# A change to a kernel

A Trainium2 kernel in raw Bass. Each change is traced through the code before it is run; then its result is given, and at the end why.

## The inputs

The reference program's inputs, by name, type and shape:

~~~text
x: float32 [4, 256, 128]
ctx_1024: float32 [4, 512, 128]
L0_attn_Wq: float32 [128, 128]
L0_attn_bq: float32 [128]
L0_attn_Wk: float32 [128, 128]
L0_attn_bk: float32 [128]
L0_attn_Wv: float32 [128, 128]
L0_attn_bv: float32 [128]
L0_attn_Wo: float32 [128, 128]
L0_attn_bo: float32 [128]
L0_xattn_Wq: float32 [128, 128]
L0_xattn_bq: float32 [128]
L0_xattn_Wk: float32 [128, 128]
L0_xattn_bk: float32 [128]
L0_xattn_Wv: float32 [128, 128]
L0_xattn_bv: float32 [128]
L0_ffn_Wr: float32 [8, 128]
L0_ffn_br: float32 [8]
L0_ffn_W1: float32 [8, 512, 128]
L0_ffn_b1: float32 [8, 512]
L0_ffn_W2: float32 [8, 128, 512]
L0_ffn_b2: float32 [8, 128]
~~~

## The kernel

This version passes the check below. Parts that the changes do not touch are left out, as marked.

~~~python
from contextlib import ExitStack
import concourse.bass as bass
from concourse import mybir
F32 = mybir.dt.float32
BF16 = mybir.dt.bfloat16
I32 = mybir.dt.int32
U32 = mybir.dt.uint32
ALU = mybir.AluOpType
ACT = mybir.ActivationFunctionType
AX = mybir.AxisListType
P = 128
B, S, D = 4, 256, 128
NT = S // P
TILES = B * NT
H = 16
DK = D // H
SK = 512
KT = SK // P
# ... lines 19 to 25 stand in the diff
REGION = B * S + P
ROWS = E * REGION + P
LATE = S // P + 1
XW = D + 4
NOBODY = 1 << 20
FT = (B * S - E) // P + E
FT_OFTEN = FT - 2
EBITS, EWORD = 3, 8
RBITS, RWORD = 7, 3
FTE = -(-FT // EWORD) * EWORD
FTR = -(-FT // RWORD) * RWORD
FTP = max(FTE, FTR)
assert E <= 1 << EBITS and ROWS // P <= 1 << RBITS
# ... lines 39 to 58 stand in the diff
         ("warm", -1, 6), ("norm2", -1, 0), ("x2t", -1, 0), ("warm", -1, 2), ("route", -1, 0),
         ("rank", -1, 0), ("warm", -1, 18)]
def schedule():
    out = list(START)
    for r in range(B):
        out += [(kind, r + rel, u) for kind, rel, u in ROUND if 0 <= r + rel < B and (r > 0 or rel >= 0)]
    return out + [(kind, B + rel, u) for kind, rel, u in CHAIN]
def expert_schedule(first, past):
    out = [("gather", first, 0)]
    for i in range(first, past + 1):
        out += [("gather", i + 1, 0), ("up", i, 0), ("down", i - 1, 0)]
    return [p for p in out if first <= p[1] < past]
USES = {"proj": "mm", "ctx": "mm", "max": "s", "shift": "m", "exp": "s", "back": "m", "out": "m",
        "x1t": "m", "q2": "m", "relu": "s", "cross": "m", "x2t": "m", "route": "m", "rank": "m",
        "gather": "m", "up": "s", "down": "m"}
def slots(order):
    at = {"s": 0, "m": 0}
    out = {}
    for piece in order:
        for j, ring in enumerate(USES.get(piece[0], "")):
            out[(*piece, j)] = (at[ring] % 2, at[ring] // 2)
            at[ring] += 1
    return out
def decoder_kernel(nc, xtok, xT, ctxT, wts, cols, rows, w1T, w2T, b1c, b2r, tables, out):
    order = schedule()
    spans = [(0, FT_OFTEN), (FT_OFTEN, FT)]
    place = slots(order + expert_schedule(*spans[0]) + expert_schedule(*spans[1]))
    norm_at = {p: n + 1 for n, p in enumerate(q for q in order if q[0] in ("out", "cross"))}
    norms = len(norm_at)
# ... lines 88 to 94 stand in the diff
            return ctx.enter_context(nc.sbuf_tensor(name, shape, dt))
        def psum(name, cols_):
            return ctx.enter_context(nc.psum_tensor(name, [P, cols_], F32))
        def sem(name):
            return ctx.enter_context(nc.semaphore(name))
        w_sb = sb("w_sb", [P, 7 * D + E])
        cols_sb = sb("cols_sb", [P, 5])
        rows_sb = sb("rows_sb", [P, 2 * D + E])
        xT_sb = sb("xT_sb", [P, B * S])
        x_sb = sb("x_sb", [P, TILES, D])
        ctxT_sb = sb("ctxT_sb", [P, B * SK])
        w2_sb = sb("w2_sb", [P, E, FC, D])
        b1_sb = sb("b1_sb", [P, E * FC])
        b2_sb = sb("b2_sb", [P, E, D])
        tab_sb = sb("tab_sb", [P, NTAB])
        def W(i):
            return w_sb[:, i * D:(i + 1) * D] if i < WR else w_sb[:, WR * D:WR * D + E]
        def R(i):
            return rows_sb[:, i * D:(i + 1) * D] if i < BR else rows_sb[:, BR * D:BR * D + E]
        ident = sb("ident", [P, P])
        identb = sb("identb", [P, P], BF16)
        maskb = sb("maskb", [P, 4, P], BF16)
        before = sb("before", [P, P], BF16)
# ... lines 118 to 124 stand in the diff
        fills = tab_sb[0:1, S + 2 * E:S + 3 * E]
        lower = tab_sb[0:1, S + 3 * E:S + 3 * E + E * E].rearrange("p (a b) -> p a b", a=E)
# ... lines 127 to 137 stand in the diff
        es = sb("es", [P, EBUF, 1024])
        osb = sb("osb", [P, 4, S])
        rden = sb("rden", [P, NT, H])
        attn = sb("attn", [P, NT, D])
        attnT = sb("attnT", [P, S])
# ... lines 143 to 147 left out
        x1 = sb("x1", [P, TILES, D])
        x1T = sb("x1T", [P, S])
        q2T = sb("q2T", [P, S])
        k2T = sb("k2T", [P, KBUF, SK])
        v2 = sb("v2", [P, KBUF, KT, D])
        sc2 = sb("sc2", [P, KT, S])
        x2 = sb("x2", [P, TILES, XW])
# ... lines 155 to 158 left out
        hotb = sb("hotb", [P, TILES, E], BF16)
        slotf = sb("slotf", [P, NT])
        regionb = sb("regionb", [1, E], BF16)
        slot32 = sb("slot32", [P, TILES], I32)
# ... lines 163 to 176 left out
        room = es[:, :, :].rearrange("p k n -> p (k n)")
# ... lines 178 to 186 left out
        token_room = qx[:, :, :, :].rearrange("p b h t -> p (b h t)").bitcast(F32)
# ... lines 188 to 197 left out
        s_full = [sem(f"s_full{i}") for i in range(2)]
        s_free = [sem(f"s_free{i}") for i in range(2)]
        m_full = [sem(f"m_full{i}") for i in range(2)]
        m_free = [sem(f"m_free{i}") for i in range(2)]
# ... lines 202 to 225 stand in the diff
        pv_done = sem("pv_done")
        osb_ready = sem("osb_ready")
        turned = sem("turned")
        attn_ready = sem("attn_ready")
# ... lines 230 to 237 left out
        ld_b2 = sem("ld_b2")
        ld_tab = sem("ld_tab")
# ... lines 240 to 246 left out
        block = ctx.enter_context(nc.Block())
        def filled(eng, name, piece, j=0):
            slot, n = place[(*piece, j)]
            eng.wait_ge(ring[name][1][slot], n + 1)
            return ring[name][0][slot], ring[name][2][slot]
        def taken(eng, name, piece, j=0):
            slot, n = place[(*piece, j)]
            eng.wait_ge(ring[name][2][slot], n + 1)
        def vacant(pe, name, piece, j=0):
            slot, n = place[(*piece, j)]
            if n:
                pe.wait_ge(ring[name][2][slot], n)
            return ring[name][0][slot], ring[name][1][slot]
# ... lines 260 to 262 left out
                    for i in range(per_word)]
        def tile_experts(eng):
            return [e for k in range(FTE // EWORD) for e in word_values(eng, eword32, k, EBITS, EWORD, E - 1)]
        def tile_count(eng):
# ... lines 267 to 300 stand in the diff
                    sp.dma_start(w2_sb[:, e, :, :].rearrange("p c d -> p (c d)"), w2T[:, e * FC * D:(e + 1) * FC * D])\
                        .then_inc(ld_ffn, 16)
                if kind == "rank" and b == B - 2:
                    sp.wait_ge(ends_ready, 1)
                    for e in range(E):
                        row = sp.value_load(end32[0:1, e:e + 1], min_val=0, max_val=(E - 1) * REGION + (B - 1) * S)
                        sp.dma_start(sorted_dram[bass.ds(row, LATE * P), :].rearrange("(n p) w -> p n w", p=P),
                                     blank[:, :].unsqueeze(1).to_broadcast([P, LATE, XW])).then_inc(blanked, 16)
                if kind == "shift":
# ... lines 310 to 323 stand in the diff
                if i == len(experts):
                    experts.extend(word_values(sp, eword32, i // EWORD, EBITS, EWORD, E - 1))
                if i >= WBUF:
                    filled(sp, "s", ("up", i - WBUF, 0))
                sp.dma_start(w1_t[i % WBUF].rearrange("p (a f) -> p a f", a=1),
                             w1T.rearrange("p (e f) -> p e f", e=E)[:, bass.ds(experts[i], 1), :])\
                             .then_inc(w1_full[i % WBUF], 16)
            def load_tokens(i):
                if i == len(blocks):
                    blocks.extend(word_values(sp, rword32, i // RWORD, RBITS, RWORD, E * REGION // P))
                if i == 0:
                    sp.wait_ge(placed, 16 * TILES)
                sp.dma_start(xt[i], sorted_dram[bass.ds(blocks[i] * P, P), :]).then_inc(xt_full[i], 16)
            for i in range(2):
                load_w1(i)
            sp.wait_ge(table_ready, 2)
# ... lines 340 to 342 left out
                    load_w1(i + 2)
            with sp.If(tile_count(sp) > FT_OFTEN):
                for i in range(FT_OFTEN, FT):
                    load_w1(i)
# ... lines 347 to 353 stand in the diff
                ins.then_inc(signal, 1)
                pool.wait_ge(signal, signals[signal.name])
            own(pool.memset(ident[:, :], 0.0))
            own(pool.memset(maskb[:, :, :], 0.0))
            own(pool.affine_select(out=ident[:, :], in_=ident[:, :], compare_op=ALU.not_equal, fill=1.0, base=0,
                                   pattern=[[-1, P]], channel_multiplier=1))
# ... lines 360 to 387 stand in the diff
                    own(pool.tensor_tensor(rstd[:, k, :], var[:, k, :], mhalf[:, 0:NT], ALU.pow), rstd_ready)
                if kind == "rank":
                    if b == B - 1:
                        pool.wait_ge(blanked, 16 * (E + 1))
# ... lines 392 to 395 left out
            def write_tile(i):
                pool.wait_ge(yo_ready, i + 1)
                pool.indirect_dma_start(out=out, out_offset=bass.IndirectOffsetOnAxis(
                    ap=xt[i][:, D:D + 1].bitcast(I32), axis=0), in_=yo[i], in_offset=None,
                    bounds_check=B * S - 1, oob_is_err=False).then_inc(done, 16)
# ... lines 401 to 404 left out
            pool.wait_ge(table_ready, 1)
            count = tile_count(pool)
            write_tiles(*spans[0])
            with pool.If(count > FT_OFTEN):
# ... lines 409 to 433 stand in the diff
                        act.wait_ge(pv_done, 4 * (b - KBUF + 1))
                    act.activation(vx[:, b % KBUF, :, :, 0:DK].rearrange("p t h d -> p (t h) d"),
                                   vp[:, 0:NT * D].rearrange("p (t h d) -> p (t h) d", t=NT, h=H), ACT.Copy)\
                                   .then_inc(free, 1)
                if kind == "ctx":
                    k2, free = filled(act, "m", piece, 0)
                    if b >= KBUF:
                        filled(act, "s", ("relu", b - KBUF, 0))
                    act.activation(k2T[:, b % KBUF, :], k2[:, :], ACT.Identity, bias=cols_sb[:, XBK:XBK + 1])\
                        .then_inc(free, 1)
                if kind == "shift":
                    mt, _f = filled(act, "m", piece)
                    if b >= 2:
                        act.wait_ge(shifted[b - 2][u], 32)
                    act.activation(mshift[:, b % 2, u, 0, :], mt[0:H, 0:P], ACT.Copy, scale=-1.0).then_inc(mhi_ready, 1)
                if kind == "exp":
                    sc, free = filled(act, "s", piece)
                    k = NU * b + u
# ... lines 452 to 458 stand in the diff
                        act.wait_ge(turned, b)
                    act.activation(osb[:, 0:2, :], ps_o[:, 0:512].rearrange("p (g q) -> p g q", g=2), ACT.Copy)
                    act.activation(osb[:, 2:4, :], ps_o[:, 512:1024].rearrange("p (g q) -> p g q", g=2),
                                   ACT.Copy).then_inc(osb_ready, 1)
                if kind == "back":
                    at, free = filled(act, "m", piece)
                    act.activation(attnT[:, :], at[:, 0:S], ACT.Identity, bias=cols_sb[:, BV:BV + 1]).then_inc(free, 1)
                if kind == "x1t":
                    at, free = filled(act, "m", piece)
                    act.activation(x1T[:, :], at[:, 0:S], ACT.Copy).then_inc(free, 1)
                if kind == "q2":
                    at, free = filled(act, "m", piece)
                    act.activation(q2T[:, :], at[:, 0:S], ACT.Identity, bias=cols_sb[:, XBQ:XBQ + 1]).then_inc(free, 1)
                if kind == "relu":
                    at, free = filled(act, "s", piece)
                    act.activation(sc2[:, :, :], at[:, :].rearrange("p (k q) -> p k q", k=KT), ACT.Relu)\
                        .then_inc(free, 1)
                if kind == "x2t":
                    at, free = filled(act, "m", piece)
                    act.activation(x2T[:, :], at[:, 0:S], ACT.Copy).then_inc(free, 1)
# ... lines 479 to 486 left out
            def tiles(first, past):
                for piece in expert_schedule(first, past):
# ... lines 489 to 491 left out
                    if kind == "gather":
                        at, free = filled(act, "m", piece)
                        if i >= 2:
                            filled(act, "s", ("up", i - 2, 0))
                        act.activation(xsT[i % 2], at[:, 0:P], ACT.Copy).then_inc(free, 1)
                    if kind == "up":
                        at, free = filled(act, "s", piece)
                        if i >= 2:
                            filled(act, "m", ("down", i - 2, 0))
                        for c in range(FC):
                            ins = act.activation(hT[i % 2][:, c * P:(c + 1) * P], at[:, c * P:(c + 1) * P], ACT.Relu,
                                                 bias=b1_sb[:, bass.ds(experts[i] * FC + c, 1)])
                        ins.then_inc(free, 1)
                for i in range(past - 3, past):
                    if i >= first:
                        deviation(i)
            tiles(*spans[0])
            with act.If(count > FT_OFTEN):
# ... lines 510 to 516 stand in the diff
            for piece in order:
# ... lines 518 to 528 stand in the diff
                    mm.then_inc(full, 1)
                if kind == "ctx":
                    pe.wait_ge(ld_ctx[2 * b // B], 16)
                    pe.wait_ge(ld_w, 16)
                    cT = ctxT_sb[:, b * SK:(b + 1) * SK]
                    k2, full = vacant(pe, "m", piece, 0)
                    pe.matmul(k2[:, :], W(XK), cT, start=True, stop=True).then_inc(full, 1)
                    v, full = vacant(pe, "m", piece, 1)
# ... lines 537 to 548 stand in the diff
                    hs = 512 // keys
                    for bank in range(2):
                        o = sc[:, bank * 512:(bank + 1) * 512].rearrange("p (h k) -> p h k", h=hs)
                        pe.matmul(o[:, :, t * P:keys], identb[:, :], maskb[:, 0:hs, :], start=True, stop=False,
# ... lines 553 to 559 stand in the diff
                    pe.wait_ge(attn_ready, B)
                    keep_warm(u)
                if kind == "shift":
                    for last in (NU // 2 * (u + 1) - 2, NU // 2 * (u + 1) - 1):
                        taken(pe, "s", ("max", b, last))
                    mt, full = vacant(pe, "m", piece)
                    pe.transpose(mt[0:H, 0:P], mx[:, b % 2, u * H // 2:(u + 1) * H // 2, :].rearrange("p h t -> p (h t)"),
                                 ident[:, :]).then_inc(full, 1)
# ... lines 568 to 580 stand in the diff
                    if u == 0:
                        taken(pe, "m", ("proj", b, 0), 1)
                        if b:
                            pe.wait_ge(attn_ready, b)
                    for kt in range(NT):
                        for j in range(4):
                            h = 4 * u + j
                            k, at = where(kt, h)
                            qs = S - kt * P
                            mm = pe.matmul(ps_o[VW * j:VW * (j + 1), u * S + kt * P:(u + 1) * S], vx[:, b % KBUF, kt, h, :],
                                           es[:, (NU * b + k) % EBUF, at:at + qs], start=(kt == 0), stop=(kt == 1))
                    mm.then_inc(pv_done, 1)
                if kind == "turn":
                    pe.wait_ge(osb_ready, b + 1)
                    for t in range(NT):
                        for g in range(4):
                            mm = pe.transpose(ps_o[:, t * 512 + g * P:t * 512 + (g + 1) * P],
                                              osb[:, g, t * P:(t + 1) * P], ident[:, :])
                    mm.then_inc(turned, 1)
                if kind == "back":
                    pe.wait_ge(attn_ready, b + 1)
                    at, full = vacant(pe, "m", piece)
                    for t in range(NT):
                        mm = pe.transpose(at[:, t * P:(t + 1) * P], attn[:, t, :], ident[:, :])
                    mm.then_inc(full, 1)
                if kind == "out":
                    taken(pe, "m", ("back", b, 0))
                    y, full = vacant(pe, "m", piece)
                    for t in range(NT):
                        mm = pe.matmul(y[:, t * D:(t + 1) * D], attnT[:, t * P:(t + 1) * P], W(WO), start=True, stop=True)
                    mm.then_inc(full, 1)
                if kind == "x1t":
                    pe.wait_ge(x1_ready, b + 1)
                    at, full = vacant(pe, "m", piece)
                    for t in range(NT):
                        mm = pe.transpose(at[:, t * P:(t + 1) * P], x1[:, b * NT + t, :], ident[:, :])
                    mm.then_inc(full, 1)
                if kind == "q2":
                    taken(pe, "m", ("x1t", b, 0))
                    at, full = vacant(pe, "m", piece)
                    pe.matmul(at[:, 0:S], W(XQ), x1T[:, :], start=True, stop=True).then_inc(full, 1)
                if kind == "relu":
                    taken(pe, "m", ("q2", b, 0))
                    taken(pe, "m", ("ctx", b, 0))
                    at, full = vacant(pe, "s", piece)
# ... lines 626 to 628 left out
                    mm.then_inc(full, 1)
                if kind == "cross":
# ... lines 631 to 637 left out
                    mm.then_inc(full, 1)
                if kind == "x2t":
# ... lines 640 to 643 left out
                    mm.then_inc(full, 1)
                if kind == "route":
# ... lines 646 to 650 left out
                    mm.then_inc(full, 1)
                if kind == "rank":
                    pe.wait_ge(hot_ready, b + 1)
                    if b == 0:
                        pe.wait_ge(consts, 2)
# ... lines 656 to 664 left out
                    mm.then_inc(full, 1)
# ... lines 666 to 670 left out
            def tiles(first, past):
                for piece in expert_schedule(first, past):
                    kind, i, _u = piece
                    if kind == "gather":
                        pe.wait_ge(xt_full[i], 16)
                        at, full = vacant(pe, "m", piece)
                        pe.transpose(at[:, 0:P], xt[i][:, 0:D], ident[:, :]).then_inc(full, 1)
                    if kind == "up":
                        pe.wait_ge(w1_full[i % WBUF], 16 * (i // WBUF + 1))
                        taken(pe, "m", ("gather", i, 0))
                        at, full = vacant(pe, "s", piece)
                        for c in range(FC):
                            mm = pe.matmul(at[:, c * P:(c + 1) * P], w1_t[i % WBUF][:, c * P:(c + 1) * P], xsT[i % 2],
                                           start=True, stop=True)
                        mm.then_inc(full, 1)
                    if kind == "down":
                        taken(pe, "s", ("up", i, 0))
                        at, full = vacant(pe, "m", piece)
                        w2 = w2_sb[:, bass.ds(experts[i], 1), :, :].rearrange("p a c d -> p (a c) d")
                        for c in range(FC):
                            mm = pe.matmul(at[:, 0:D], hT[i % 2][:, c * P:(c + 1) * P], w2[:, c, :],
                                           start=(c == 0), stop=(c == FC - 1))
                        mm.then_inc(full, 1)
# ... lines 694 to 697 left out
        def _(v):
            link = [0]
            def mark(ins):
                link[0] += 1
                ins.then_inc(dve, 1)
                return link[0]
            def own(ins):
                v.wait_ge(dve, mark(ins))
            def variance(k):
                for t in range(NT):
                    ins = v.bn_stats(stats[:, t, :], z[k][:, t, :])
                own(ins)
                for t in range(NT):
                    ins = v.bn_aggr(mv[:, k, t, :], stats[:, t, :])
                own(ins)
                v.tensor_scalar(var[:, k, :], mv[:, k, :, 1], EPS, None, ALU.add).then_inc(var_ready, 1)
            def normalise(k, dst, ready):
                for t in range(NT):
# ... lines 716 to 740 stand in the diff
                    if b >= KBUF:
                        filled(v, "m", ("cross", b - KBUF, 0))
                    v.tensor_tensor(v2[:, b % KBUF, :, :], vp[:, :].rearrange("p (k d) -> p k d", k=KT),
                                    R(XBV).unsqueeze(1).to_broadcast([P, KT, D]), ALU.add).then_inc(free, 1)
                if kind == "max":
                    sc, free = filled(v, "s", piece)
                    t, h0, n = max_unit(u)
                    if u == 0 and b >= 2:
                        filled(v, "m", ("shift", b - 2, 1))
                    v.tensor_reduce(mx[:, b % 2, h0:h0 + n, t], sc[:, :].rearrange("p (h k) -> p h k", h=n), AX.X,
                                    ALU.max).then_inc(free, 1)
                if kind == "shift":
                    mt, free = filled(v, "m", piece)
                    v.wait_ge(mhi_ready, 2 * b + u + 1)
                    v.scalar_tensor_tensor(out=mshift[:, b % 2, u, 1, :], in0=mt[0:H, 0:P], scalar=-1.0,
# ... lines 756 to 762 stand in the diff
                    e = es[:, (NU * b + u) % EBUF, :].rearrange("p (h q) -> p h q", h=nh)
                    v.scalar_tensor_tensor(out=e, in0=e, scalar=CEIL, in1=decay[:, 0:qs].unsqueeze(1).to_broadcast([P, nh, qs]),
                                           op0=ALU.min, op1=ALU.mult).then_inc(p_ready, 1)
                if kind == "turn":
                    v.wait_ge(turned, b + 1)
                    o = ps_o[:, :].rearrange("p (t h w) -> p t h w", t=NT, h=H)
                    if b:
                        filled(v, "m", ("back", b - 1, 0))
                    for t in range(NT):
                        ins = v.reciprocal(rden[:, t, :], o[:, t, :, DK])
                    own(ins)
                    for t in range(NT):
                        ins = v.tensor_tensor(attn[:, t, :].rearrange("p (h d) -> p h d", h=H), o[:, t, :, 0:DK],
                                              rden[:, t, :].unsqueeze(2).to_broadcast([P, H, DK]), ALU.mult)
                        if t == 0:
                            own(ins)
                    ins.then_inc(attn_ready, 1)
                if kind == "out":
                    y, free = filled(v, "m", piece)
                    v.wait_ge(residual_ready, 1)
                    if b:
                        v.wait_ge(x1_ready, b)
                    ins = v.tensor_tensor(z[0][:, :, :], y[:, 0:NT * D].rearrange("p (t d) -> p t d", t=NT),
                                          x_sb[:, b * NT:(b + 1) * NT, :], ALU.add)
                    ins.then_inc(free, 1)
                    taken(v, "m", piece)
# ... lines 789 to 792 left out
                if kind == "cross":
                    y, free = filled(v, "m", piece)
# ... lines 795 to 797 left out
                    ins = v.tensor_tensor(z[1][:, :, :], y[:, 0:NT * D].rearrange("p (t d) -> p t d", t=NT),
                                          x1[:, b * NT:(b + 1) * NT, :], ALU.add)
                    ins.then_inc(free, 1)
# ... lines 801 to 805 left out
                if kind == "route":
# ... lines 807 to 809 left out
                    v.tensor_tensor(lg[:, :, :], at[:, 0:NT * E].rearrange("p (t e) -> p t e", t=NT),
                                    R(BR).unsqueeze(1).to_broadcast([P, NT, E]), ALU.add).then_inc(free, 1)
# ... lines 812 to 821 left out
                if kind == "rank":
# ... lines 823 to 830 left out
                    v.tensor_copy(total[:, :], at[0:1, NT * E:(NT + 1) * E]).then_inc(free, 1)
# ... lines 832 to 854 left out
            v.wait_ge(ld_b2, 16)
# ... lines 856 to 866 left out
            def tiles(first, past):
                own(residual(first))
                for piece in expert_schedule(first, past):
                    kind, i, _u = piece
                    if kind == "down":
                        at, free = filled(v, "m", piece)
                        k = i % ZBUF
                        v.tensor_tensor(zt[k], at[:, 0:D], xres[i % 2], ALU.add).then_inc(free, 1)
# ... lines 875 to 877 left out
                        v.tensor_scalar(vart[:, k:k + 1], mvt[:, k, 1:2], EPS, None, ALU.add).then_inc(vart_ready, 1)
# ... lines 879 to 888 left out
NTAB = S + 3 * E + E * E + FTP * E + 2 * FTP
# ... lines 890 to 898 left out
    half, k = divmod(u, NU // 2)
# ... lines 900 to 904 left out
def kernel(**inputs):
# ... lines 906 to 925 left out
    for name, v in arrays.items():
        arrays[name] = np.ascontiguousarray(v)
        args.append(nc.dram_tensor(name, v.shape, mybir.dt.from_np(v.dtype), kind="ExternalInput").ap())
    args.append(nc.dram_tensor("out", (B * S, D), F32, kind="ExternalOutput").ap())
# ... lines 930 to 932 left out
~~~

## The check

Each version is built for the chip and then run in the instruction-level simulator with its race detector on. The run must end, and the outputs must be finite and agree with the reference within bounds. A version can fail by a data race, a semaphore race, a deadlock, NaN or inf, wrong values, a read of memory that it has not written, or a refusal by the build. The simulator fills memory that was never written with NaN and refuses most reads of bytes that still belong to an earlier tile.

## Change 1, to the kernel above

~~~diff
--- before.py
+++ after.py
@@ -19,7 +19,7 @@
 E, FF = 8, 512
 FC = FF // P
 PARTS = 3
-MROW = 96
+PAIRS = PARTS * PARTS * DK
 VW = 32
 EPS = 1e-5
 DECAY = 0.25
@@ -39,20 +39,21 @@
 WBUF = 6
 ZBUF = 4
 ONES2 = 0x3F803F80
+TCOLS = S + 2 * E
 SHUT = -1e30
 CEIL = 1e30
 UNITS = [(0, 0, 4), (0, 4, 4), (1, 0, 8), (0, 8, 4), (0, 12, 4), (1, 8, 8)]
 NU = len(UNITS)
 KBUF = 3
 EBUF = 7
-START = [("proj", 0, 0), ("proj", 1, 0), ("ctx", 0, 0), ("ctx", 1, 0), ("max", 0, 0), ("max", 0, 1),
-         ("max", 0, 2), ("max", 0, 3), ("max", 0, 4), ("max", 0, 5), ("shift", 0, 0), ("shift", 0, 1)]
+START = [("proj", 0, 0), ("proj", 1, 0), ("rouse", 0, 8), ("max", 0, 0), ("max", 0, 1), ("max", 0, 2),
+         ("max", 0, 3), ("shift", 0, 0), ("max", 0, 4), ("max", 0, 5), ("shift", 0, 1)]
 ROUND = [("pv", -1, 2), ("max", 1, 0), ("pv", -1, 3), ("evac", -1, 0), ("max", 1, 1), ("x2t", -2, 0),
          ("max", 1, 2), ("turn", -1, 0), ("exp", 0, 0), ("exp", 0, 1), ("back", -1, 0), ("out", -1, 0),
          ("exp", 0, 2), ("norm1", -1, 0), ("proj", 2, 0), ("route", -2, 0), ("exp", 0, 3), ("exp", 0, 4),
          ("x1t", -1, 0), ("exp", 0, 5), ("max", 1, 3), ("q2", -1, 0), ("pv", 0, 0), ("relu", -1, 0),
          ("pv", 0, 1), ("rank", -2, 0), ("shift", 1, 0), ("max", 1, 4), ("max", 1, 5), ("cross", -1, 0),
-         ("ctx", 2, 0), ("shift", 1, 1), ("norm2", -1, 0)]
+         ("ctx", 0, 0), ("shift", 1, 1), ("norm2", -1, 0)]
 CHAIN = [("pv", -1, 2), ("pv", -1, 3), ("evac", -1, 0), ("turn", -1, 0), ("back", -1, 0), ("out", -1, 0),
          ("x2t", -2, 0), ("warm", -1, 8), ("norm1", -1, 0), ("route", -2, 0), ("x1t", -1, 0),
          ("warm", -1, 2), ("q2", -1, 0), ("rank", -2, 0), ("warm", -1, 1), ("relu", -1, 0), ("cross", -1, 0),
@@ -88,7 +89,7 @@
     WQ, WK, WV, WO, XQ, XK, XV, WR = range(8)
     BQ, BK, XBQ, XBK, BV = range(5)
     BO, XBV, BR = range(3)
-    parts_dram = nc.dram_tensor("parts_dram", [B, 1 + PARTS, D, PARTS * S], BF16, kind="Internal").ap()
+    parts_dram = nc.dram_tensor("parts_dram", [B, 2, PARTS, DK, H, S], BF16, kind="Internal").ap()
     sorted_dram = nc.dram_tensor("sorted_dram", [ROWS, XW], F32, kind="Internal").ap()
     with ExitStack() as ctx:
         def sb(name, shape, dt=F32):
@@ -118,7 +119,7 @@
         onesb = sb("onesb", [P, P], BF16)
         blank = sb("blank", [P, XW])
         mhalf = sb("mhalf", [P, NT])
-        bq_scaled = sb("bq_scaled", [P, 1])
+        ones = sb("ones", [2, S], BF16)
         decay = tab_sb[:, 0:S]
         rank8 = tab_sb[:, S:S + E]
         region = tab_sb[:, S + E:S + 2 * E]
@@ -127,11 +128,10 @@
         number = tab_sb[0:1, S + 3 * E + E * E:S + 3 * E + E * E + FTP * E].rearrange("p (i e) -> p i e", e=E)
         eplace = tab_sb[0:1, NTAB - 2 * FTP:NTAB - FTP]
         rplace = tab_sb[0:1, NTAB - FTP:NTAB]
-        qk32 = sb("qk32", [P, 2, 2, S])
-        rest = sb("rest", [P, 2, 2, S])
-        parts = sb("parts", [P, 2, 2 * PARTS - 1, 2, S], BF16)
-        qx = sb("qx", [P, KBUF, H, S], BF16)
-        kx = sb("kx", [P, KBUF, H, S], BF16)
+        rest = sb("rest", [P, 2, S])
+        parts = sb("parts", [P, 2, 2, PARTS, S], BF16)
+        qx = sb("qx", [P, B, H, S], BF16)
+        kx = sb("kx", [P, B, H, S], BF16)
         vx = sb("vx", [P, KBUF, NT, H, VW])
         mx = sb("mx", [P, 2, H, NT])
         mshift = sb("mshift", [H, 2, 2, 2, P], BF16)
@@ -202,24 +202,27 @@
         ring = {"s": (ps_s, s_full, s_free), "m": (ps_m, m_full, m_free)}
         ld_w = sem("ld_w")
         ld_rows = sem("ld_rows")
+        ld_qk = sem("ld_qk")
         ld_x0 = sem("ld_x0")
+        ld_cols = sem("ld_cols")
+        ld_wv = sem("ld_wv")
         ld_xT = sem("ld_xT")
         ld_x = sem("ld_x")
         ld_ctx = [sem(f"ld_ctx{i}") for i in range(2)]
         ld_ffn = sem("ld_ffn")
-        stored = [[sem(f"stored{b}_{k}") for k in range(1 + PARTS)] for b in range(B)]
-        spread = [sem(f"spread{b}") for b in range(B)]
+        stored = [[sem(f"stored{b}_{w}") for w in range(2)] for b in range(B)]
+        spread = [[sem(f"spread{b}_{half}") for half in range(2 if b == 0 else 1)] for b in range(B)]
         shifted = [[sem(f"shifted{b}_{u}") for u in range(2)] for b in range(B)]
         pool_done = sem("pool_done")
         consts = sem("consts")
-        zeroed = sem("zeroed")
+        ones_ready = sem("ones_ready")
+        ones_rows = sem("ones_rows")
         residual_ready = sem("residual_ready")
         dve = sem("dve")
         var_ready = sem("var_ready")
         rstd_ready = sem("rstd_ready")
         vx_ready = sem("vx_ready")
         first_part = sem("first_part")
-        bq_ready = sem("bq_ready")
         parts_ready = sem("parts_ready")
         mhi_ready = sem("mhi_ready")
         p_ready = sem("p_ready")
@@ -267,34 +270,52 @@
             return eng.value_load(ntiles32[0:1, 0:1], min_val=0, max_val=FT)
         @block.sync
         def _(sp):
-            sp.dma_start(w_sb[:, 0:3 * D], wts[:, 0:3 * D]).then_inc(ld_x0, 16)
-            sp.dma_start(xT_sb[:, 0:S], xT[:, 0:S]).then_inc(ld_x0, 16)
-            sp.dma_start(cols_sb[:, :], cols).then_inc(ld_x0, 16)
-            sp.dma_start(xT_sb[:, S:], xT[:, S:]).then_inc(ld_xT, 16)
-            sp.dma_start(w_sb[:, 3 * D:], wts[:, 3 * D:]).then_inc(ld_w, 16)
-            half = B * SK // 2
-            sp.dma_start(ctxT_sb[:, 0:half], ctxT[:, 0:half]).then_inc(ld_ctx[0], 16)
+            sp.dma_start(w_sb[:, 0:2 * D], wts[:, 0:2 * D]).then_inc(ld_qk, 16)
+            sp.dma_start(w_sb[:, 2 * D:3 * D], wts[:, 2 * D:3 * D]).then_inc(ld_wv, 16)
+            sp.dma_start(xT_sb[:, S:2 * S], xT[:, S:2 * S]).then_inc(ld_xT, 16)
+            sp.wait_ge(ones_ready, 1)
+            sp.dma_start(kx[PAIRS:PAIRS + 2, :, :, :].rearrange("o b h t -> o (b h) t"),
+                         ones[:, :].unsqueeze(1).to_broadcast([2, B * H, S])).then_inc(ones_rows, 16)
+            span = B * SK // 2
             for piece in order:
                 kind, b, u = piece
                 if kind == "proj":
-                    for k in range(1 + PARTS):
-                        sp.wait_ge(parts_ready, 3 * b + min(k + 1, 3))
-                        src = parts[:, b % 2, 0:PARTS, 0, :] if k == 0 else parts[:, b % 2, k - 1:k - 1 + PARTS, 1, :]
-                        sp.dma_start(parts_dram[b, k].rearrange("p (i t) -> p i t", i=PARTS), src)\
-                            .then_inc(stored[b][k], 16)
-                    sp.wait_ge(zeroed, min(2 * b + 2, B + KBUF))
-                    if b >= KBUF:
-                        filled(sp, "s", ("exp", b - KBUF, NU - 1))
-                    for x, k, c in [(qx, 0, c) for c in range(PARTS)] + [(kx, 1 + c, c) for c in range(PARTS)]:
-                        sp.wait_ge(stored[b][k], 16)
-                        sp.dma_start(x[c * PARTS * DK:(c + 1) * PARTS * DK, b % KBUF, :, :], parts_dram[b, k].rearrange(
-                            "(h d) (i t) -> (d i) h t", d=DK, i=PARTS)).then_inc(spread[b], 16)
+                    def store(w, i):
+                        sp.dma_start(parts_dram[b, w, i].rearrange("d h t -> h d t"), parts[:, b % 2, w, i, :])\
+                            .then_inc(stored[b][w], 16)
+                    for w in range(2):
+                        sp.wait_ge(first_part, 2 * b + w + 1)
+                        store(w, 0)
+                    for w in range(2):
+                        for i in range(1, PARTS):
+                            sp.wait_ge(parts_ready, 4 * b + 2 * w + i)
+                            store(w, i)
+                    for part in range(2 if b == 0 else 1):
+                        n = H // 2 if b == 0 else H
+                        heads = slice(part * n, (part + 1) * n)
+                        q_rows, k_rows = [parts_dram[b, w, :, :, heads, :].rearrange("i d h t -> i d (h t)") for w in range(2)]
+                        sp.wait_ge(stored[b][0], 16 * PARTS)
+                        for c in range(PARTS):
+                            sp.dma_start(qx[c * PARTS * DK:(c + 1) * PARTS * DK, b, heads, :],
+                                         q_rows[c].unsqueeze(0).to_broadcast([PARTS, DK, n * S])).then_inc(spread[b][part], 16)
+                        sp.wait_ge(stored[b][1], 16 * PARTS)
+                        sp.dma_start(kx[0:PAIRS, b, heads, :], k_rows.rearrange("i d n -> (i d) n").unsqueeze(0)
+                                     .to_broadcast([PARTS, PARTS * DK, n * S])).then_inc(spread[b][part], 16)
                     if b == 0:
-                        sp.dma_start(tab_sb[:, :], tables).then_inc(ld_tab, 16)
+                        sp.dma_start(tab_sb[:, 0:TCOLS], tables[:, 0:TCOLS]).then_inc(ld_tab, 16)
+                        sp.dma_start(tab_sb[0:1, TCOLS:], tables[0:1, TCOLS:]).then_inc(ld_tab, 16)
+                        sp.dma_start(xT_sb[:, 2 * S:], xT[:, 2 * S:]).then_inc(ld_xT, 16)
+                    if b == 1:
+                        sp.dma_start(w_sb[:, 3 * D:], wts[:, 3 * D:]).then_inc(ld_w, 16)
+                        sp.dma_start(ctxT_sb[:, 0:span], ctxT[:, 0:span]).then_inc(ld_ctx[0], 16)
+                        sp.dma_start(x_sb[:, :, :], xtok.rearrange("(n p) d -> p n d", p=P)).then_inc(ld_x, 16)
                     if b == 2:
                         sp.dma_start(b1_sb[:, :], b1c).then_inc(ld_ffn, 16)
                         sp.wait_ge(blank_ready, 1)
                         sp.dma_start(sorted_dram[E * REGION:, :], blank[:, :]).then_inc(blanked, 16)
+                        sp.dma_start(ctxT_sb[:, span:], ctxT[:, span:]).then_inc(ld_ctx[1], 16)
+                        sp.dma_start(b2_sb[:, :, :].rearrange("p e d -> p (e d)"), b2r.partition_broadcast(P))\
+                            .then_inc(ld_b2, 16)
                 if kind == "max" and 0 <= NU * (b - 1) + u < E:
                     e = NU * (b - 1) + u
                     filled(sp, "s", piece)
@@ -310,14 +331,8 @@
                     taken(sp, "m", piece)
                     heads = slice(u * H // 2, (u + 1) * H // 2)
                     for i in range(2):
-                        sp.dma_start(qx[MROW + i:MROW + i + 1, b % KBUF, heads, :].rearrange("o h (t q) -> o (h t) q", t=NT),
+                        sp.dma_start(qx[PAIRS + i:PAIRS + i + 1, b, heads, :].rearrange("o h (t q) -> o (h t) q", t=NT),
                                      mshift[:, b % 2, u, i, :]).then_inc(shifted[b][u], 16)
-                    if b == 0 and u == 0:
-                        sp.dma_start(x_sb[:, :, :], xtok.rearrange("(n p) d -> p n d", p=P)).then_inc(ld_x, 16)
-                    if b == 0 and u == 1:
-                        sp.dma_start(ctxT_sb[:, half:], ctxT[:, half:]).then_inc(ld_ctx[1], 16)
-                        sp.dma_start(b2_sb[:, :, :].rearrange("p e d -> p (e d)"), b2r.partition_broadcast(P))\
-                            .then_inc(ld_b2, 16)
             sp.wait_ge(table_ready, 1)
             experts, blocks = [], []
             def load_w1(i):
@@ -347,7 +362,7 @@
                     load_tokens(i)
         @block.gpsimd
         def _(pool):
-            pool.dma_start(rows_sb[:, :], rows.partition_broadcast(P)).then_inc(ld_rows, 16)
+            pool.dma_start(cols_sb[:, :], cols).then_inc(ld_cols, 16)
             signals = {}
             def own(ins, signal=pool_done):
                 signals[signal.name] = signals.get(signal.name, 0) + 1
@@ -360,28 +375,22 @@
             own(pool.affine_select(out=maskb[:, :, :], in_=maskb[:, :, :], compare_op=ALU.is_ge, fill=SHUT, base=0,
                                    pattern=[[0, 4], [-1, P]], channel_multiplier=1))
             own(pool.tensor_copy(identb[:, :], ident[:, :]), consts)
-            for b in range(KBUF):
-                own(pool.memset(qx[64:P, b, :, :].bitcast(U32), 0), zeroed)
-                own(pool.memset(kx[64:P, b, :, :].bitcast(U32), 0))
-                own(pool.memset(kx[MROW:MROW + 2, b, :, :].bitcast(U32), ONES2), zeroed)
-            pool.wait_ge(ld_x, 16)
-            pool.wait_ge(ld_rows, 16)
-            own(pool.tensor_tensor(x_sb[:, :, :], x_sb[:, :, :],
-                                   R(BO).unsqueeze(1).to_broadcast([P, TILES, D]), ALU.add), residual_ready)
+            pool.dma_start(rows_sb[:, :], rows.partition_broadcast(P)).then_inc(ld_rows, 16)
             own(pool.memset(blank[:, :], 0.0))
             own(pool.memset(blank[:, D:D + 1].bitcast(I32), NOBODY), blank_ready)
             own(pool.memset(mhalf[:, :], -0.5))
             own(pool.memset(x2[:, :, D:XW], 0.0))
             own(pool.iota(x2[:, :, D].bitcast(I32), pattern=[[P, TILES]], base=0, channel_multiplier=1))
             own(pool.memset(onesb[:, :], 1.0))
-            pool.wait_ge(ld_tab, 16)
-            own(pool.tensor_copy(regionb[:, :], region[0:1, :]))
             own(pool.affine_select(out=before[:, :], in_=onesb[:, :], compare_op=ALU.is_gt, fill=0.0, base=0,
-                                   pattern=[[1, P]], channel_multiplier=-1), consts)
+                                   pattern=[[1, P]], channel_multiplier=-1))
+            pool.wait_ge(ld_tab, 32)
+            own(pool.tensor_copy(regionb[:, :], region[0:1, :]), consts)
+            pool.wait_ge(ld_x, 16)
+            pool.wait_ge(ld_rows, 16)
+            own(pool.tensor_tensor(x_sb[:, :, :], x_sb[:, :, :],
+                                   R(BO).unsqueeze(1).to_broadcast([P, TILES, D]), ALU.add), residual_ready)
             for kind, b, u in order:
-                if kind == "exp" and u == NU - 1 and b + KBUF < B:
-                    filled(pool, "s", (kind, b, u))
-                    own(pool.memset(qx[MROW:MROW + 2, b % KBUF, :, :].bitcast(U32), 0), zeroed)
                 if kind in ("out", "cross"):
                     pool.wait_ge(var_ready, norm_at[(kind, b, u)])
                     k = 0 if kind == "out" else 1
@@ -409,25 +418,18 @@
                 write_tiles(*spans[1])
         @block.scalar
         def _(act):
-            act.wait_ge(ld_x0, 48)
-            act.activation(bq_scaled[:, :], cols_sb[:, BQ:BQ + 1], ACT.Copy, scale=float(DK) ** -0.5)\
-                .then_inc(bq_ready, 1)
-            act.wait_ge(bq_ready, 1)
+            act.dma_start(xT_sb[:, 0:S], xT[:, 0:S]).then_inc(ld_x0, 16)
+            act.wait_ge(ld_cols, 16)
             for piece in order:
                 kind, b, u = piece
                 if kind == "proj":
-                    qk, free = filled(act, "m", piece, 0)
                     if b >= 2:
-                        act.wait_ge(parts_ready, 3 * (b - 1))
-                    act.activation(qk32[:, b % 2, 0, :], qk[:, 0:S], ACT.Identity, bias=bq_scaled[:, :],
-                                   scale=float(DK) ** -0.5)
-                    act.activation(qk32[:, b % 2, 1, :], qk[:, S:2 * S], ACT.Identity,
-                                   bias=cols_sb[:, BK:BK + 1]).then_inc(free, 1)
-                    taken(act, "m", piece, 0)
-                    if b >= 2:
-                        for k in range(1 + PARTS):
-                            act.wait_ge(stored[b - 2][k], 16)
-                    act.activation(parts[:, b % 2, 0, :, :], qk32[:, b % 2, :, :], ACT.Copy).then_inc(first_part, 1)
+                        for w in range(2):
+                            act.wait_ge(stored[b - 2][w], 16 * PARTS)
+                    qk, _f = filled(act, "m", piece, 0)
+                    for w in range(2):
+                        act.activation(parts[:, b % 2, w, 0, :], qk[:, w * S:(w + 1) * S], ACT.Identity,
+                                       bias=cols_sb[:, BQ + w:BQ + w + 1]).then_inc(first_part, 1)
                     vp, free = filled(act, "m", piece, 1)
                     act.wait_ge(vx_ready, 1)
                     if b >= KBUF:
@@ -452,7 +454,7 @@
                     if k >= EBUF:
                         ob, ou = divmod(k - EBUF, NU)
                         act.wait_ge(pv_done, 4 * ob + (2 if ou < 3 else 4))
-                    act.activation(es[:, k % EBUF, :], sc[:, :], ACT.Exp).then_inc(free, 1)
+                    act.activation(es[:, k % EBUF, :], sc[:, :], ACT.Exp, scale=float(DK) ** -0.5).then_inc(free, 1)
                 if kind == "evac":
                     act.wait_ge(pv_done, 4 * b + 4)
                     if b:
@@ -510,7 +512,8 @@
                 tiles(*spans[1])
         @block.tensor
         def _(pe):
-            pe.wait_ge(ld_x0, 48)
+            pe.wait_ge(ld_x0, 16)
+            pe.wait_ge(ld_qk, 16)
             def keep_warm(times):
                 for _i in range(times):
                     pe.matmul(ps_o[:, 0:512], identb[:, :], maskb[:, :, :], start=True, stop=True)
@@ -518,11 +521,13 @@
                 kind, b, u = piece
                 if kind == "proj":
                     if b:
-                        pe.wait_ge(ld_xT, 16)
+                        pe.wait_ge(ld_xT, 16 if b == 1 else 32)
                     xTb = xT_sb[:, b * S:(b + 1) * S]
                     qk, full = vacant(pe, "m", piece, 0)
                     pe.matmul(qk[:, 0:S], W(WQ), xTb, start=True, stop=True)
                     pe.matmul(qk[:, S:2 * S], W(WK), xTb, start=True, stop=True).then_inc(full, 1)
+                    if b == 0:
+                        pe.wait_ge(ld_wv, 16)
                     v, full = vacant(pe, "m", piece, 1)
                     for t in range(NT):
                         mm = pe.matmul(v[:, t * D:(t + 1) * D], xTb[:, t * P:(t + 1) * P], W(WV), start=True, stop=True)
@@ -537,12 +542,12 @@
                     for t in range(KT):
                         mm = pe.matmul(v[:, t * D:(t + 1) * D], cT[:, t * P:(t + 1) * P], W(XV), start=True, stop=True)
                     mm.then_inc(full, 1)
+                if kind == "rouse":
+                    pe.wait_ge(consts, 1)
+                    keep_warm(u)
                 if kind == "max":
-                    if u == 0:
-                        pe.wait_ge(spread[b], 16 * 2 * PARTS)
-                        pe.wait_ge(zeroed, min(2 * b + 2, B + KBUF))
-                        if b == 0:
-                            pe.wait_ge(consts, 1)
+                    if u == 0 or b == 0 and u == NU // 2:
+                        pe.wait_ge(spread[b][u // (NU // 2) if b == 0 else 0], 16 * (PARTS + 1))
                     sc, full = vacant(pe, "s", piece)
                     t, h0, _n = max_unit(u)
                     keys = (t + 1) * P
@@ -553,7 +558,7 @@
                                   skip_group_check=True)
                         for j in range(hs):
                             h = h0 + bank * hs + j
-                            mm = pe.matmul(o[:, j, :], qx[:, b % KBUF, h, t * P:(t + 1) * P], kx[:, b % KBUF, h, 0:keys],
+                            mm = pe.matmul(o[:, j, :], qx[0:PAIRS, b, h, t * P:(t + 1) * P], kx[0:PAIRS, b, h, 0:keys],
                                            start=False, stop=(j == hs - 1), skip_group_check=True)
                     mm.then_inc(full, 1)
                 if kind == "warm":
@@ -568,13 +573,15 @@
                 if kind == "exp":
                     if u % (NU // 2) == 0:
                         pe.wait_ge(shifted[b][u // (NU // 2)], 32)
+                        if b == 0 and u == 0:
+                            pe.wait_ge(ones_rows, 16)
                     sc, full = vacant(pe, "s", piece)
                     kt, h0, n = UNITS[u]
                     qs = S - kt * P
                     for j in range(n):
                         h = h0 + j
-                        mm = pe.matmul(sc[:, j * qs:(j + 1) * qs], kx[:, b % KBUF, h, kt * P:(kt + 1) * P],
-                                       qx[:, b % KBUF, h, kt * P:S], start=True, stop=True)
+                        mm = pe.matmul(sc[:, j * qs:(j + 1) * qs], kx[0:PAIRS + 2, b, h, kt * P:(kt + 1) * P],
+                                       qx[0:PAIRS + 2, b, h, kt * P:S], start=True, stop=True)
                     mm.then_inc(full, 1)
                 if kind == "pv":
                     pe.wait_ge(p_ready, NU * b + (3 if u < 2 else 6))
@@ -716,25 +723,32 @@
                     ins = v.tensor_scalar(dst[:, t, :], z[k][:, t, :], mv[:, k, t, 0:1], rstd[:, k, t:t + 1],
                                           ALU.subtract, ALU.mult)
                 ins.then_inc(ready, 1)
+            v.memset(ones[:, :].bitcast(U32), ONES2).then_inc(ones_ready, 1)
             v.memset(vx[:, :, :, :, :].rearrange("p b t h w -> p (b t h) w")[:, :, DK + 1:VW], 0.0)
             v.memset(vx[:, :, :, :, :].rearrange("p b t h w -> p (b t h) w")[:, :, DK:DK + 1], 1.0)\
                 .then_inc(vx_ready, 1)
             for piece in order:
                 kind, b, u = piece
                 if kind == "proj":
-                    v.wait_ge(first_part, b + 1)
-                    qk, r = qk32[:, b % 2, :, :], rest[:, b % 2, :, :]
-                    p = [parts[:, b % 2, i, :, :] for i in range(PARTS)]
-                    rests = [mark(v.tensor_tensor(r[:, w, :], qk[:, w, :], p[0][:, w, :], ALU.subtract)) for w in range(2)]
-                    seconds = []
+                    qk, free = ring["m"][0][place[(*piece, 0)][0]], ring["m"][2][place[(*piece, 0)][0]]
+                    if b == 0:
+                        v.wait_ge(ld_cols, 16)
+                    if b >= 2:
+                        for w in range(2):
+                            v.wait_ge(stored[b - 2][w], 16 * PARTS)
                     for w in range(2):
-                        v.wait_ge(dve, rests[w])
-                        seconds.append(mark(v.tensor_copy(p[1][:, w, :], r[:, w, :])))
-                    for w in range(2):
-                        v.wait_ge(dve, seconds[w])
-                        v.tensor_tensor(p[2][:, w, :], r[:, w, :], p[1][:, w, :], ALU.subtract).then_inc(parts_ready, 1)
-                    v.tensor_copy(parts[:, b % 2, PARTS:2 * PARTS - 1, 1, :], parts[:, b % 2, 0:PARTS - 1, 1, :])\
-                        .then_inc(parts_ready, 1)
+                        p = [parts[:, b % 2, w, i, :] for i in range(PARTS)]
+                        v.wait_ge(first_part, 2 * b + w + 1)
+                        ins = v.scalar_tensor_tensor(out=rest[:, w, :], in0=qk[:, w * S:(w + 1) * S], scalar=cols_sb[:, BQ + w:BQ + w + 1],
+                                                     in1=p[0], op0=ALU.add, op1=ALU.subtract)
+                        if w == 0:
+                            own(ins)
+                        else:
+                            ins.then_inc(free, 1)
+                            taken(v, "m", piece)
+                        v.tensor_copy(p[1], rest[:, w, :]).then_inc(parts_ready, 1)
+                        v.wait_ge(parts_ready, 4 * b + 2 * w + 1)
+                        v.tensor_tensor(p[2], rest[:, w, :], p[1], ALU.subtract).then_inc(parts_ready, 1)
                 if kind == "ctx":
                     vp, free = filled(v, "m", piece, 1)
                     v.wait_ge(ld_rows, 16)
@@ -756,7 +770,7 @@
                                            in1=mshift[:, b % 2, u, 0, :], op0=ALU.mult, op1=ALU.subtract)\
                                            .then_inc(free, 1)
                 if kind == "exp":
-                    v.wait_ge(ld_tab, 16)
+                    v.wait_ge(ld_tab, 32)
                     taken(v, "s", piece)
                     kt, h0, nh = UNITS[u]
                     qs = S - kt * P
~~~

### Trace

1. The hunks in order.
 - Constants: `PAIRS = PARTS * PARTS * DK` = 3·3·8 = 72 replaces `MROW`, and `TCOLS` is new.
 - Order: "rouse" is added, shift 0 moves up, and ctx moves to ("ctx", 0, 0) in each round.
 - Buffers: `parts_dram` is reshaped, `ones` is new, `qk32` goes, `rest` and `parts` shrink, and `qx` and `kx` take B = 4 slots.
 - Semaphores: `ld_qk`, `ld_cols`, `ld_wv`, `ones_ready` and `ones_rows` are new. `stored` is per w and `spread` per half. `zeroed` and `bq_ready` go.
 - SP: loads are reordered, `ld_xT` gets two DMAs, `ld_tab` gets two, and stores and spreads are rewritten.
 - Pool: the `qx`/`kx` memsets go and constants are reordered.
 - ACT: it loads xT, writes part 0 straight from PSUM, and moves the scale into Exp.
 - PE: new waits, and operands cut to 72 or 74 rows.
 - DVE: it memsets `ones`, forms `rest` from PSUM, and frees the qk slot.

2. Do the spreads pair the parts properly? The store writes DRAM [d, h, t] viewed as h d t, 16·8 = 128 rows of 256, matching the `parts` partitions. `qx` rows c·24 to c·24+23 hold part c repeated three times over d. `kx` rows c·24+i·8+d hold part i for every c. The 72-row contraction therefore sums all nine pairs. The shape difference [24, n, 256] against [3, 8, n·256] has equal element counts and order; the printed shift DMA likewise pairs [1, 16, 128] with [16, 128]. No fault in the values.

3. Are rows 72 and 73 valid? `kx[PAIRS:PAIRS + 2` is filled from `ones` after `ones_ready`. The first exp waits `ones_rows` 16 and `shifted[0][0]` 32, and u = 3 waits the second half. ONES2 = 0x3F803F80 has seven low zero bits and needs 23 significant bits, so it is exact even through VectorE's fp32 path. The max matmuls read only `qx[0:PAIRS`, and the max and exp matmuls never read rows above 73. This removes the need for `zeroed`.

4. Is the scale consistent? The bias `cols_sb[:, BQ + w...]` is unscaled, the max is unscaled, and Exp multiplies (score − max) by DK^-0.5. The result is the same quantity as before.

5. The spread counts: 3 q DMAs plus 1 k DMA give 64, and the wait is `16 * (PARTS + 1)` = 64. Batch 0 uses half 0 at u = 0 and half 1 at u = 3. Batches 1 to 3 index only [0]. `stored[b][w]` gets three increments of 16 and every wait is for 48. Each is the full total, so no partial fill can pass.

6. The parts ring. `parts_ready` rises by four per batch: w = 0 gives 4b+1 and 4b+2, w = 1 gives 4b+3 and 4b+4. SP waits 4b+2w+i, which agrees. At b = 2, ACT and DVE wait `stored[0]` 48 for both w, so slot 0 is drained. DVE waits `first_part` 2b+w+1 before reading p[0]. `rest[:, 0]` has `own`; `rest[:, 1]` is followed by `taken`. The data edges hold.

7. The qk PSUM bank. `qk` is [P, 512] fp32 at most, 2 KiB, one bank. ACT reads columns 0..255 (first_part 1), then 256..511 (first_part 2). DVE starts reading columns 0..255 at `first_part` 1, while ACT may be reading 256..511. Does a line separate them? None does: the wait for 2 comes only at w = 1. The Trainium skill, "PSUM — Partial Sum Buffer", states that a ScalarE read and a VectorE read of one bank and quadrant collide even on disjoint columns. This is a hazard on silicon. Whether the check's detector counts two reads is not shown.

8. Freeing the slot: DVE alone increments `free`, at w = 1 after `first_part` 2b+2. ACT's reads are therefore finished, and PE's `vacant` stays sound.

9. The `ld_xT` waits. SP issues `xT[:, S:2 * S]` with +16 at the start, and after batch 0's spreads `xT_sb[:, 2 * S:]` with another +16. PE at proj 1 waits `16 if b == 1 else 32`. Is the second DMA held behind the first, or behind PE's wait? Before issuing it, SP has waited `ones_ready`, `first_part` 1 and 2, `parts_ready` 1 to 4, `stored[0][0]` 48 and `stored[0][1]` 48. These come from DVE, ACT and DMAs fed by PE's proj 0 qk matmul, which signals before `pe.wait_ge(ld_wv, 16)` and before proj 1. None depends on `ld_xT` or on PE passing proj 1. SP has no wait on `ld_xT`.

10. Both DMAs can thus be in flight while PE stands at `ld_xT` ≥ 16. The Trainium skill, "DMA: Bandwidth & Descriptors", says that completion on one issuing engine is not FIFO, and that two in-flight DMAs sharing a semaphore can meet a lower wait early. Increments of the second can fill the 16 while columns 256..511 are incomplete, and proj 1 then reads `xT_sb[:, S:2S]`. That is a wait which different increments can meet. The other split loads avoid it: `ld_ctx` keeps two semaphores, and `ld_tab` is waited for 32 = its total.

11. Deadlock? PE's rouse waits `consts` 1, from Pool's `identb` copy, reached without any load. SP's proj 1 precedes its shift 0, and PE has proj 1 before max 0, so stores of batch 1 proceed. `blank_ready` for proj 2 comes before Pool's ld_tab wait. `ld_x` and `ld_w` are issued at proj 1. ctx 0 on PE precedes relu 0 in round 1, and ctx 3 needs relu 0 only. The chain advances.

12. Space: `qx` and `kx` grow 16 KiB; `qk32` (4), `rest` (2) and `parts` (4) give back 10 KiB; `ones` adds 512 B. The total cannot be formed, as allocations are left out. The layout of `token_room` over `qx` is also left out, but the view grows rather than shrinks.

13. Weighing. Values, counts and slot reuse close. Two faults remain. The `ld_xT` wait of 16 with a second unordered DMA on the same semaphore is structural and depends on no timing. The two-reader bank overlap of step 7 comes earlier in time, but only counts if read against read is checked. The forecast is a semaphore race on `ld_xT`, with the bank conflict as the alternative.

Verdict before the run: it fails with a semaphore race (chance of passing: 32 in 100).

### Result

The version failed with a data race.

~~~text
PsumBankConflict: PSUM bank conflict (core 0): DVE READ(ps_m0) and the earlier Activation READ(ps_m0) both use PSUM bank 4, partitions 0-31, and nothing orders them: the earlier instruction is Activation instruction #3 and engine DVE is only synchronized with Activation instructions through #2.
Prior Instruction I-845 : ACT Activation out=[dt.bfloat16@parts_set+768:[[3072, 128], [1, 256]]] in=[dt.float32@ps_m0_set+256:[[512, 128], [1, 256]], dt.float32@cols_sb_set+1:[[5, 128], [1, 1]], 1, 0] func=ActivationFunctionType.Identity  update:S[first_part]++1
Current Instruction I-3275 : DVE TensorScalarPtr wait:S[first_part]>=1 out=[dt.float32@rest_set:[[512, 128], [1, 256]]] in=[dt.float32@ps_m0_set:[[512, 128], [1, 256]], dt.float32@cols_sb_set:[[5, 128], [1, 1]], dt.bfloat16@parts_set:[[3072, 128], [1, 256]]] op0=AluOpType.add reverse0=False op1=AluOpType.subtract reverse1=False apply_transpose=False is_tensor_scalar_addr=False is_scalar_tensor_tensor=True is_tensor_tensor_scan=False negate_second_output=False  update:S[dve]++1
~~~

## Trying a fix

Step 7 found it: DVE's `rest` read of `ps_m0` waits `first_part` >= 1, while Activation #3, unordered beyond #2, reads columns 256 on of bank 4. DVE must await both reads. The `ld_xT` race of step 10 also needs curing, with a semaphore per load.

~~~diff
--- before.py
+++ after.py
@@ -208,4 +208,5 @@
         ld_wv = sem("ld_wv")
         ld_xT = sem("ld_xT")
+        ld_xT_rest = sem("ld_xT_rest")
         ld_x = sem("ld_x")
         ld_ctx = [sem(f"ld_ctx{i}") for i in range(2)]
@@ -305,5 +306,5 @@
                         sp.dma_start(tab_sb[:, 0:TCOLS], tables[:, 0:TCOLS]).then_inc(ld_tab, 16)
                         sp.dma_start(tab_sb[0:1, TCOLS:], tables[0:1, TCOLS:]).then_inc(ld_tab, 16)
-                        sp.dma_start(xT_sb[:, 2 * S:], xT[:, 2 * S:]).then_inc(ld_xT, 16)
+                        sp.dma_start(xT_sb[:, 2 * S:], xT[:, 2 * S:]).then_inc(ld_xT_rest, 16)
                     if b == 1:
                         sp.dma_start(w_sb[:, 3 * D:], wts[:, 3 * D:]).then_inc(ld_w, 16)
@@ -522,5 +523,5 @@
                 if kind == "proj":
                     if b:
-                        pe.wait_ge(ld_xT, 16 if b == 1 else 32)
+                        pe.wait_ge(ld_xT if b == 1 else ld_xT_rest, 16)
                     xTb = xT_sb[:, b * S:(b + 1) * S]
                     qk, full = vacant(pe, "m", piece, 0)
@@ -739,5 +740,5 @@
                     for w in range(2):
                         p = [parts[:, b % 2, w, i, :] for i in range(PARTS)]
-                        v.wait_ge(first_part, 2 * b + w + 1)
+                        v.wait_ge(first_part, 2 * b + 2)
                         ins = v.scalar_tensor_tensor(out=rest[:, w, :], in0=qk[:, w * S:(w + 1) * S], scalar=cols_sb[:, BQ + w:BQ + w + 1],
                                                      in1=p[0], op0=ALU.add, op1=ALU.subtract)
~~~

At 2b + 2 both ACT reads of the qk bank are complete, and ACT issues them without waiting on DVE within that batch, so no cycle arises. Each `xT` load after the first batch's now has a semaphore that is waited for at its full 16. One semaphore is added, no buffer grows. The risk left is a fault in the reordered loads or in left-out lines that the early stop hid. Chance of passing: 80 in 100.

The patched version passed the check.

The run confirms that the patched version passes; it was not run on a chip. With `2 * b + 2` DVE reads the bank only after both ACT reads, which cures the conflict and gives up the overlap of DVE's first read with ACT's second. No run tested the `ld_xT_rest` hunk alone. The cause's "`ld_xT` race of step 10" is false: `stored[0][0]` and `stored[0][1]` already stand between the two loads, so that hunk is not needed: it spends one more semaphore and adds no order.

## Why change 1 failed

The deciding rule, from the Trainium skill's PSUM page, is that two engines may not use one bank and quadrant at once, reads and disjoint columns included. Before the change only ACT read the qk tile in PSUM. It filled `qk32`, and DVE worked from that SBUF copy.

A chip would be harmed where the reads overlap: the page measured such a pair raising `PSUM_COLLISION`, with wrong data.

The trace in hindsight. Step 7 found the exact pair, then left it open: "Whether the check's detector counts two reads is not shown." The check's list does not name bank conflicts, but it does name data races, which is how this conflict was classed, and the PSUM page cited there includes reads against reads. Step 13 therefore wrongly ranked it below `ld_xT`.

Step 10 is false. It asked whether both `ld_xT` DMAs could be in flight, and ignored what step 9 had listed: SP waits `stored[0][0]` and `stored[0][1]` for 48 before issuing the second. By the DMA page, a semaphore increment lands only after every earlier write from that SDMA engine. The store's outer dims, 128 and 16, likely give all 16 engines, so the first xT load on SP has landed by then. The second load's increments come after those that the wait for 16 counts, which is safe, and FIFO completion is not needed for this. The patched version split the semaphore, so its pass does not test the point.

Step 11 has a smaller slip: ctx 3 does not need relu 0 only, since DVE also waits `filled(v, "m", ("cross", b - KBUF, 0))`, that is cross 0. Cross 0 stands in round 1 and ctx 3 in round 3, so the conclusion holds.

To carry over. When a change makes a second engine read a PSUM tile, compare the reads by bank and quadrant, not by column, and require an order even between two reads. Before calling two DMAs on one semaphore a race, follow the completion waits the issuer makes between them, and the engines those cover.
